# A change to a kernel

A Trainium2 kernel in raw Bass. Each change is traced through the code before it is run; then its result is given, and at the end why.

## The inputs

From the reference program:

~~~python
kernel_name = 'mk_decoder_preln_d4_seqx_r8_1f1ff6'
~~~

The reference program's inputs, by name, type and shape:

~~~text
x: float32 [8, 256, 128]
ctx_1024: float32 [8, 512, 128]
mask_BxSxS2_ik1: int32 [8, 256, 512]
mask_SxS2_ik0: int32 [256, 512]
L0_attn_wq: float32 [128, 1024]
L0_attn_wk_down: float32 [128, 64]
L0_attn_wv_down: float32 [128, 64]
L0_attn_wk_up: float32 [32, 128]
L0_attn_wv_up: float32 [32, 128]
L0_attn_wo: float32 [1024, 128]
L0_xattn_w_q: float32 [128, 128]
L0_xattn_w_k: float32 [128, 128]
L0_xattn_w_v: float32 [128, 128]
L0_xattn_w_o: float32 [128, 128]
L0_ffn_gate_w: float32 [16, 128]
L0_ffn_w1: float32 [16, 128, 512]
L0_ffn_w2: float32 [16, 512, 128]
L1_attn_Wq: float32 [8, 128, 16]
L1_attn_bq: float32 [8, 16]
L1_attn_Wk: float32 [8, 128, 16]
L1_attn_bk: float32 [8, 16]
L1_attn_Wv: float32 [8, 128, 16]
L1_attn_bv: float32 [8, 16]
L1_attn_Wc2q: float32 [8, 16, 8]
L1_attn_bc2q: float32 [8, 8]
L1_attn_Wo: float32 [128, 128]
L1_attn_bo: float32 [128]
L1_attn_g1: float32 [128]
L1_attn_beta1: float32 [128]
L1_attn_g2: float32 [128]
L1_attn_beta2: float32 [128]
L1_attn_W1: float32 [128, 512]
L1_attn_b1: float32 [512]
L1_attn_Wm: float32 [512, 8]
L1_attn_bm: float32 [8]
L1_attn_Wqo: float32 [8, 512]
L1_attn_bqo: float32 [512]
L1_attn_W2: float32 [512, 128]
L1_attn_b2: float32 [128]
L1_xattn_Wq: float32 [128, 128]
L1_xattn_bq: float32 [128]
L1_xattn_Wk: float32 [128, 128]
L1_xattn_bk: float32 [128]
L1_xattn_Wv: float32 [128, 128]
L1_xattn_bv: float32 [128]
L1_xattn_Wo: float32 [128, 128]
L1_xattn_bo: float32 [128]
L1_ffn_gate_query: float32 [16, 128]
L1_ffn_log_temp: float32 []
L1_ffn_w1: float32 [16, 128, 512]
L1_ffn_b1: float32 [16, 512]
L1_ffn_w2: float32 [16, 512, 128]
L1_ffn_b2: float32 [16, 128]
L2_attn_Wq: float32 [128, 1024]
L2_attn_Wkv: float32 [128, 512]
L2_attn_Wo: float32 [1024, 128]
L2_attn_bo: float32 [128]
L2_xattn_Wq: float32 [128, 128]
L2_xattn_bq: float32 [128]
L2_xattn_Wk: float32 [128, 128]
L2_xattn_bk: float32 [128]
L2_xattn_Wv: float32 [128, 128]
L2_xattn_bv: float32 [128]
L2_ffn_gate_w: float32 [8, 128]
L2_ffn_expert_gate: float32 [8, 352, 128]
L2_ffn_expert_up: float32 [8, 352, 128]
L2_ffn_expert_down: float32 [8, 128, 352]
L2_ffn_shared_gate: float32 [352, 128]
L2_ffn_shared_up: float32 [352, 128]
L2_ffn_shared_down: float32 [128, 352]
L3_attn_Wa: float32 [3072, 128]
L3_attn_Wout_w: float32 [128, 1024]
L3_attn_Wout_b: float32 [128]
L3_xattn_Wq: float32 [128, 128]
L3_xattn_bq: float32 [128]
L3_xattn_Wk: float32 [128, 128]
L3_xattn_bk: float32 [128]
L3_xattn_Wv: float32 [128, 128]
L3_xattn_bv: float32 [128]
L3_xattn_Wo: float32 [128, 128]
L3_xattn_bo: float32 [128]
L3_ffn_router_w: float32 [32, 128]
L3_ffn_router_b: float32 [32]
L3_ffn_weights1: float32 [32, 128, 32]
L3_ffn_bias1: float32 [32, 32]
L3_ffn_weights2: float32 [32, 32, 128]
L3_ffn_bias2: float32 [32, 128]
~~~

## The kernel

This version passes the check below. Parts that the changes do not touch are left out, as marked.

~~~python
import concourse.bass as bass
from concourse import mybir
from concourse.alu_op_type import AluOpType as ALU
from contextlib import ExitStack
import numpy as np
F32 = mybir.dt.float32
BF16 = mybir.dt.bfloat16
I32 = mybir.dt.int32
U32 = mybir.dt.uint32
ACT = mybir.ActivationFunctionType
AX = mybir.AxisListType.X
P = 128
B = 8
S = 256
QT = S // P
NT = B * QT
KX = 512
# ... lines 18 to 23 stand in the diff
RING = 8
BANK = 512
MASKED_FINITE = -1e9
MASKED = -1e30
# ... lines 28 to 31 left out
        self.sem, self.per_pass = sem, per_pass
    def after(self, b, k):
        return b * self.per_pass + (k + 1)
def wait_step(eng, step, b, k):
    eng.wait_ge(step.sem, step.after(b, k))
class Semaphores:
    def __init__(self, nc, ctx, prefix):
        self.nc, self.ctx, self.prefix, self.used, self.steps = nc, ctx, prefix, [], []
    def __call__(self, name):
        self.used.append(self.ctx.enter_context(self.nc.semaphore(self.prefix + name)))
        return self.used[-1]
    def step(self, name, per_pass):
        self.steps.append(Step(self(name), per_pass))
        return self.steps[-1]
    def start(self, eng):
        for step in self.steps:
            eng.sem_inc(step.sem, 1)
    def clear(self):
        numbers = sorted(s.num for s in self.used)
        runs = []
        for n in numbers:
            if runs and runs[-1][1] == n:
                runs[-1][1] = n + 1
            else:
                runs.append([n, n + 1])
        with self.nc.Block() as block:
            @block.sync
            def _(sp):
                for first, end in runs:
                    sp.sem_clear(range(first, end))
class Ahead:
    def __init__(self, nc, ctx, name, kept, w):
        self.kept, self.used, self.w, self.tiles, self.loads, self.own = kept, 0, w, {}, [], True
        self.sem = ctx.enter_context(nc.semaphore(name + "_weights_ahead"))
    def take(self, name, shape, source=None, loaded=True):
# ... lines 67 to 74 left out
        if loaded:
            self.loads.append((view, self.w[name] if source is None else source))
# ... lines 77 to 81 left out
def plan_cross(a, cfg):
# ... lines 83 to 85 left out
    for b in range(2):
        a.loads.append((a.tiles["src"][:, b, :], a.w["ctxT"][b]))
# ... lines 88 to 94 left out
def plan_rows(a, cfg):
    nkc, heads, kd = cfg["kchunks"], cfg["chunks"] * P // cfg["kd"], cfg["kd"]
# ... lines 97 to 131 left out
def attention(nc, x_sb, const, w, cfg, ahead):
    H, hd, nkeys = cfg["heads"], cfg["hd"], cfg["nkeys"]
# ... lines 134 to 142 left out
    nkt = nkeys // P
    vcols = cfg["vcols"]
    small = hd < 32
    gh = 4 if small else hpc
    groups = H // gh
    hpu = 1 if nkeys == KX else 2
# ... lines 149 to 156 left out
    with ExitStack() as ctx:
        sb = lambda n, s, d=F32: ctx.enter_context(nc.sbuf_tensor(cfg["name"] + n, s, d))
        ps = lambda n, s, d=F32: ctx.enter_context(nc.psum_tensor(cfg["name"] + n, s, d))
        sem = Semaphores(nc, ctx, cfg["name"])
# ... lines 161 to 189 left out
        sources = ahead.tiles["src"]
        def source(par):
            return sources[:, par if small else 0, :] if cross else xT[:]
        if small:
# ... lines 194 to 205 stand in the diff
        v = sb("v", [P, 2, nkt, H, 32]) if small else sb("v", [P, 2, nkt, vcols])
        mx = sb("mx", [P, QT, H])
        mrest = sb("mrest", [P, 2, QT, H])
        mparts = sb("mparts", [P, QT, 8, 16], BF16)
# ... lines 210 to 224 left out
        items = [("x", None, "act")]
# ... lines 226 to 240 left out
        first_s = len(items)
        halves = 2 if H > 1 else 1
        half_of = lambda h: h // (H // halves)
# ... lines 244 to 249 stand in the diff
                items += [("m", half_of(h), "dve")]
        if small:
            items += [("norm", 0, "dve"), ("norm", 1, "dve"), ("headsT", 0, "act")]
# ... lines 253 to 255 left out
        stage = [0 if n < early else later.get(it[0], 1) for n, it in enumerate(items)]
        full = [sem.step(f"full_{st}_", max(1, stage.count(st))) for st in range(5)]
        took = {(who, st): sem.step(f"{who}_took_{st}_", max(1, sum(i[2] == who and stage[n] == st for n, i in enumerate(items))))
                for who in ("act", "dve") for st in range(5)}
        def item(kind, which=0):
            return [n for n, i in enumerate(items) if i[0] == kind][which]
        def made(eng, b, n):
            wait_step(eng, full[stage[n]], b, sum(stage[m] == stage[n] for m in range(n + 1)))
        def taken(eng, b, n):
            key = (items[n][2], stage[n])
# ... lines 266 to 271 stand in the diff
        qm_done = sem.step("qm_done", H)
# ... lines 273 to 283 stand in the diff
        mask_steps = sem.step("mask_steps", 4 + QT)
        m_steps = sem.step("m_steps", 5 * halves)
        t_full = sem.step("t_full", units)
# ... lines 287 to 298 left out
        def outputs(g, par):
# ... lines 300 to 302 left out
        def two_back(eng, step, b):
            if not (isinstance(b, int) and b == 0):
                wait_step(eng, step, b - 1, 0)
        def order_by_parts():
            front = [("ln", 0), ("ln_rest", 0)]
            for n, it in enumerate(items):
                if it[0] == "m":
                    front.append(("negate", it[1]))
                front.append(("item", n))
            m_first = front.index(("item", item("m")))
            if halves == 2:
                front.remove(("item", item("m", 1)))
                front.insert(m_first + M_LATER, front.pop(m_first))
            rear, g, unread = [], 0, []
            for u in range(units + 4):
                if u < units:
                    rear.append(("scores", u))
                if u == 1:
                    rear.append(("project", 0))
                if u == 2:
                    rear.append(("add", 0))
                rear += [("outputs", k) for k in unread]
                unread = []
                while g < groups and last_unit(g) + 2 <= u:
                    rear.append(("values", g))
                    unread.append(g)
                    g += 1
            both = []
            for i, (kind, k) in enumerate(rear):
                both.append((kind, k, -1 if kind in ("project", "add") else 0))
                if halves == 2 and i == M1_AT:
                    both.append(("item", item("m", 1), 0))
                places = max(1, len(rear) * 9 // 10)
# ... lines 336 to 358 stand in the diff
        furthest = 2 if small else 1
        rounds = (B - 1 - furthest) // 2
        order = [(k, off) for kind, k, off in both if kind == "item"]
        bank_of, before = {}, {}
        for pos, (n, off) in enumerate(order):
# ... lines 364 to 370 left out
        def previous(n, b):
            last_n, back = before[n]
            steps = 0
            while isinstance(b, int) and not 0 <= b - back < B:
                last_n, back = before[last_n][0], back + before[last_n][1]
                steps += 1
                if steps > 2 * len(items):
                    return None, 0
            return last_n, back
        def passes(eng, emit):
# ... lines 381 to 392 left out
                    for kind, k, off in both:
                        emit(kind, k, i * 2 + (c + off), (c + off) % 2)
            for seq in range(2 * rounds + 1, B + 1):
# ... lines 396 to 409 stand in the diff
                sem.start(sp)
                if ahead.own:
                    ahead.load(sp)
# ... lines 413 to 415 left out
                if small:
                    sp.dma_start(one_rows[:].rearrange("(p k) -> p k", k=P), const["ones_bf"][0:H * nkeys // P, :]).then_inc(
                        ones_stored, 16)
                    sp.wait_ge(ones_stored, 16)
                    for par in range(2):
                        for i in range(3):
                            sp.dma_start(k_stack[MAX_ROW + i:MAX_ROW + i + 1, par].rearrange("a h k -> a (h k)"),
                                         one_rows[:].rearrange("(a k) -> a k", a=1)).then_inc(ones_in, 16)
                def step(kind, k, b, par):
                    if kind == "ln" and isinstance(b, int) and b < 2:
                        ahead.loaded(sp)
                        sp.sem_inc(src_loaded.sem, 16)
                    elif kind == "ln" and cross:
                        back = 2 if small else 1
                        if not (isinstance(b, int) and b < back):
                            taken(sp, b - back, item("v", -1))
                        sp.dma_start(source(par), w["ctxT"][bass.ds(b, 1)].rearrange("a p k -> p (a k)")).then_inc(
                            src_loaded.sem, 16)
                        if mask_each:
                            wait_step(sp, mask_steps, b, 0)
# ... lines 436 to 447 stand in the diff
                        taken(sp, b, k)
                        sp.dma_start(m_dram[half].rearrange("i h k -> (i h) k"), m_rows[0:3 * H, half, 0]).then_inc(
                            m_stored[half].sem, 16)
                        wait_step(sp, m_stored[half], b, 16)
                        sp.dma_start(q_stack[MAX_ROW:MAX_ROW + 3, par, heads], m_dram[half][:, heads]).then_inc(
                            m_stacked[half].sem, 16)
                    if kind == "stack":
# ... lines 455 to 470 stand in the diff
            def _(pool):
                pool.memset(m_rows[:], 0.0).then_inc(ready, 1)
                pool.memset(mparts[:], 0.0).then_inc(ready, 1)
                def step(kind, k, b, par):
                    if kind == "ln":
                        wait_step(pool, ln_done, b, QT * 2 + 1)
                        pool.tensor_tensor(rstd[:], mean_var[:, :, 1], const["minus_half"][:, 0:QT],
                                           ALU.pow).then_inc(ln_pool.sem, 1)
# ... lines 479 to 486 stand in the diff
                        taken(pool, b, item("k"))
                        split(pool, "k", k_split, b)
                    if kind == "item" and rope and items[k][0] in "qk":
                        if k == 1:
                            two_back(pool, t_full, b)
                        taken(pool, b, k)
                        for j in range(2):
                            r = slice(64 * j, 64 * j + 64)
                            is_q = items[k][0] == "q"
                            out = qm[r, par, cfg["pairs"][items[k][1]][j], :] if is_q else kT[r, par, items[k][1], :]
                            pool.tensor_tensor(out, turned[r, k % 2, 0, :], turned[r, k % 2, 1, :],
                                               ALU.add).then_inc((qm_done if is_q else k_turned).sem, 1)
                passes(pool, step)
            @block.vector
            def _(dve):
                def masks_and_ready():
                    dve.wait_ge(ready, n_ready)
                    ahead.loaded(dve)
                    if masked and not mask_each:
                        dve.wait_ge(mask_loaded, 32)
                        for m, made_of in enumerate((mask_q[:], mask_k[:, 0])):
# ... lines 508 to 510 left out
                def step(kind, k, b, par):
                    if kind == "ln":
# ... lines 513 to 520 left out
                    if kind == "ln_rest":
                        wait_step(dve, ln_pool, b, 1)
                        wait_step(dve, full[stage[0]], b, 0)
                        for t in range(QT):
                            dve.tensor_scalar(xn[:, t, :], x_sb[:, bass.ds(b * QT + t, 1), :], mean_var[:, t, 0:1],
                                              rstd[:, t:t + 1], ALU.subtract, ALU.mult).then_inc(ln_done.sem, 1)
                        if mask_each:
                            wait_step(dve, masks_in, b, 16)
                            two_back(dve, t_full, b)
                            for m, dst in enumerate((mask_q[:], mask_k[:, par])):
# ... lines 531 to 540 left out
                    if kind == "split" and isinstance(b, int) and b == 0:
                        taken(dve, b, item("q8"))
                        split(dve, "q", q_split, b)
                        masks_and_ready()
                    if kind == "item" and items[k][2] == "dve":
# ... lines 546 to 548 left out
                        made(dve, b, n)
                        if kind == "q" and mask_each:
                            taken(dve, b, item("some"))
                            two_back(dve, t_full, b)
                            dve.scalar_tensor_tensor(qm[:, par, 0, :], bank[:, 0:S], b_q[:], some_row[:], ALU.add,
                                                     ALU.mult).then_inc(took_sem(n), 1)
                        elif kind in ("q", "k"):
                            if kind == "q" and a >= 2:
                                wait_step(dve, qm_done, b, 2 * (a - 1))
                            elif kind == "q":
# ... lines 559 to 606 left out
                    if kind == "negate":
# ... lines 608 to 616 left out
                        dve.scalar_tensor_tensor(mrest[:, 0, :, hs], mx[:, :, hs], -1.0, mparts[:, :, 0, hs], ALU.mult,
                                                 ALU.subtract).then_inc(m_steps.sem, 1)
# ... lines 619 to 621 left out
                        dve.tensor_tensor(mrest[:, 1, :, hs], mrest[:, 0, :, hs], mparts[:, :, 1, hs], ALU.subtract).then_inc(m_steps.sem, 1)
# ... lines 623 to 645 left out
            def _(act):
                def step(kind, k, b, par):
                    if kind == "item" and items[k][2] == "act":
# ... lines 649 to 681 left out
                        elif kind == "k":
# ... lines 683 to 687 left out
                            if qk_bias:
                                act.activation(k_out, bank[:, 0:nkeys], ACT.Identity, bias=b_k[:]).then_inc(
                                    took_sem(n), 1)
                            else:
                                act.activation(k_out, bank[:, 0:nkeys], ACT.Copy).then_inc(took_sem(n), 1)
# ... lines 693 to 715 left out
                    if kind == "outputs" and small:
# ... lines 717 to 719 left out
                        act.activation(oT[:, k, :], outputs(k, par)[:, 0, :], ACT.Copy).then_inc(o_done.sem, 1)
                passes(act, step)
            @block.tensor
            def _(pe):
                def step(kind, k, b, par):
                    if kind == "item":
                        n, it = k, items[k]
                        kind, a = it[0], it[1]
                        last_n, back = previous(n, b)
                        if last_n is not None:
                            taken(pe, b - back, last_n)
# ... lines 731 to 735 left out
                        elif kind == "some":
# ... lines 737 to 740 left out
                        elif kind == "norm":
# ... lines 742 to 744 left out
                        elif kind == "headsT":
                            taken(pe, b, item("norm", 1))
# ... lines 747 to 749 left out
                        elif kind == "lat":
                            taken(pe, b, item("x"))
                            pe.matmul(bank[0:64, 0:S], w_k[:], xT[:], start=True, stop=True)
                            last = pe.matmul(bank[0:64, S:2 * S], w_v[:], xT[:], start=True, stop=True)
                        elif kind in ("q", "q8"):
                            taken(pe, b, item("x"))
                            if isinstance(b, int) and b == 0:
# ... lines 757 to 761 left out
                        elif kind == "k":
                            if cross:
                                wait_step(pe, src_loaded, b, 16)
                            if latent:
                                taken(pe, b, item("lat"))
                                last = pe.matmul(bank[:, 0:S], k_up[:, a, :], lat[:, 0, :], start=True, stop=True)
                            else:
                                last = pe.matmul(bank[:, 0:nkeys], w_k[:, a * P:(a + 1) * P], source(par), start=True, stop=True)
# ... lines 770 to 772 left out
                        elif kind == "v":
# ... lines 774 to 784 left out
                        elif kind == "m":
# ... lines 786 to 789 left out
                        else:
                            h, qt = a
                            if n == first_s:
                                late = [m for m in range(n) if items[m][2] == "act" and stage[m] == 1] if not small else []
                                if late:
                                    taken(pe, b, late[-1])
                                if rope:
                                    wait_step(pe, k_turned, b, 2 * nkc)
# ... lines 798 to 807 stand in the diff
                                last = pe.matmul(out, queries[:, t * P:(t + 1) * P], keys[:, 0:seen_keys], start=True,
                                                 stop=small or not masked)
                                if masked and not small:
# ... lines 811 to 815 left out
                    if kind == "scores":
                        u = k
                        if u % (units // halves) == 0:
                            half = u // (units // halves)
                            if small and isinstance(b, int) and b == 0 and u == 0:
# ... lines 821 to 825 left out
                            else:
                                taken(pe, b, item("m", half))
                        if u >= 2:
# ... lines 829 to 834 stand in the diff
                                out = ps_t[:, u % 2, j * hcols + col:j * hcols + col + nq]
                                queries = q_stack[0:STACK, par, h, :] if small else qm[:, par, h, :]
                                keys = k_stack[0:STACK, par, h, :] if small else kT[:, par, cfg["kchunk"](h), :]
                                last = pe.matmul(out, keys[:, t * P:(t + 1) * P], queries[:, q0:q0 + nq], start=True,
# ... lines 839 to 849 left out
                    if kind in ("values", "values_first", "values_second"):
                        g = k
                        key_tiles = {"values": range(nkt), "values_first": (0, 1), "values_second": (2, 3)}[kind]
# ... lines 853 to 858 left out
                        elif not small and g == 1:
                            wait_step(pe, x_done, b, 0)
                        elif not small:
                            wait_step(pe, o_done, b, max(0, g - 1))
                        for i, (col, t, q0, nq) in enumerate(pieces):
                            if small and i not in key_tiles:
                                continue
                            for j in range(gh):
# ... lines 867 to 870 left out
                                if small:
                                    val, rows = v[:, par, t, h, :], slice(32 * j, 32 * j + 32)
                                else:
                                    hv = cfg["vhead"](h)
                                    val, rows = v[:, par, t, hv * hd:(hv + 1) * hd], slice(hd * j, hd * j + hd)
                                last = pe.matmul(outputs(g, par)[rows, 0, q0:q0 + nq], val, prob, start=(i == 0),
                                                 stop=(i == len(pieces) - 1), skip_group_check=True)
                        if not small:
                            for i, (col, t, q0, nq) in enumerate(pieces):
                                for j in range(gh):
# ... lines 881 to 884 left out
                                    last = pe.matmul(outputs(g, par)[hd * j:hd * j + hd, 1, q0:q0 + nq], const["ones"][:, 0:hd], prob,
                                                     start=(i == 0), stop=(i == len(pieces) - 1), skip_group_check=True)
                        if kind != "values_first":
                            last.then_inc(pv_done.sem, 1)
                    if kind == "project":
                        if small:
                            taken(pe, b, item("headsT"))
                            if isinstance(b, int) and b == B - 1:
# ... lines 893 to 899 left out
                        for t in range(QT):
                            if small:
                                last = pe.matmul(outputs(groups, par)[:, 0, t * P:(t + 1) * P], headsT[:, t * P:(t + 1) * P],
                                                 w_o[:, 0, :], start=True, stop=True)
                                continue
                            for g in range(groups):
                                last = pe.matmul(outputs(groups, par)[:, 0, t * P:(t + 1) * P], oT[:, g, t * P:(t + 1) * P],
# ... lines 907 to 910 left out
def attention_rows(nc, x_sb, const, w, cfg, ahead, follow):
# ... lines 912 to 914 left out
    GROUPS = R // RS
# ... lines 916 to 929 left out
    def put(kind, b, k=0):
# ... lines 931 to 934 left out
    for u in range(-2 * U, B * U + 2 * U + 1):
        b, part = divmod(u, U)
        first, second = cfg["slots"][part]
# ... lines 938 to 940 left out
        for kind, k, off in first:
# ... lines 942 to 949 left out
        for kind, k, off in second:
# ... lines 951 to 955 left out
    items = [o for o in order if o[0] in consumer]
# ... lines 957 to 967 left out
    with ExitStack() as ctx:
        sb = lambda n, s, d=F32: ctx.enter_context(nc.sbuf_tensor(name + n, s, d))
        ps = lambda n, s, d=F32: ctx.enter_context(nc.psum_tensor(name + n, s, d))
        sem = Semaphores(nc, ctx, name)
# ... lines 972 to 990 left out
        kT = sb("kT", [P, 2, nkc, S])
# ... lines 992 to 1044 left out
        with nc.Block() as block:
# ... lines 1046 to 1081 left out
            def _(dve):
                if rope:
                    ahead.loaded(dve)
                for o in order:
# ... lines 1086 to 1099 left out
                    if kind == "ln_rest":
# ... lines 1101 to 1103 left out
                        for t in range(QT):
                            dve.tensor_scalar(xn[:, t, :], x_sb[:, b * QT + t, :], mean_var[:, t, 0:1], rstd[:, t:t + 1],
                                              ALU.subtract, ALU.mult).then_inc(ln_done, 1)
# ... lines 1107 to 1185 left out
            def _(pe):
                ahead.loaded(pe)
                for o in order:
# ... lines 1189 to 1209 left out
                    if kind in ("q", "k"):
                        wait_taken(pe, ("x", b, 0))
                        plain, quarter = (w_q, w_qr if rope else None) if kind == "q" else (w_k, w_kr if rope else None)
# ... lines 1213 to 1279 left out
def attention_masked(nc, x_sb, const, w, name, ahead):
    KT = KX // P
# ... lines 1282 to 1286 left out
    def put(kind, b, k=0):
# ... lines 1288 to 1301 left out
    items = [o for o in order if o[0] in consumer]
# ... lines 1303 to 1307 left out
    with ExitStack() as ctx:
        sb = lambda n, s, d=F32: ctx.enter_context(nc.sbuf_tensor(name + n, s, d))
        ps = lambda n, s, d=F32: ctx.enter_context(nc.psum_tensor(name + n, s, d))
        sem = Semaphores(nc, ctx, name)
# ... lines 1312 to 1319 left out
        qT, kT, v = sb("qT", [P, 2, S]), sb("kT", [P, 2, KX]), sb("v", [P, 2, KT, P])
# ... lines 1321 to 1341 left out
        with nc.Block() as block:
# ... lines 1343 to 1367 left out
            def _(dve):
                for o in order:
# ... lines 1370 to 1383 left out
                    if kind == "ln_rest":
# ... lines 1385 to 1387 left out
                        for t in range(QT):
                            dve.tensor_scalar(xn[:, t, :], x_sb[:, b * QT + t, :], mean_var[:, t, 0:1], rstd[:, t:t + 1],
                                              ALU.subtract, ALU.mult).then_inc(ln_done, 1)
# ... lines 1391 to 1413 left out
            def _(act):
                for o in order:
# ... lines 1416 to 1427 left out
                    if kind == "k":
# ... lines 1429 to 1431 left out
                        act.activation(kT[:, par, :], ps_m[:], ACT.Identity, bias=b_k[:]).then_inc(took["act"], 1)
# ... lines 1433 to 1444 left out
            def _(pe):
                for o in order:
# ... lines 1447 to 1469 left out
                    if kind == "scores":
# ... lines 1471 to 1475 left out
                        pe.matmul(ps_s[:, u % 4, :], qT[:, par, k * P:(k + 1) * P], kT[:, par, :], start=True, stop=True).then_inc(s_full, 1)
# ... lines 1477 to 1496 left out
        sb = lambda n, s, d=F32: ctx.enter_context(nc.sbuf_tensor(name + n, s, d))
        sem = Semaphores(nc, ctx, name)
# ... lines 1499 to 1545 left out
def ffn_argmax_experts(nc, x_sb, const, w, cfg):
    E, HID = 32, 32
    CH = E * HID // P
    NB = NT * P // BANK
# ... lines 1550 to 1552 left out
    HALF = NT // 2
    BARRED = 1e30
    with ExitStack() as ctx:
        sb = lambda n, s, d=F32: ctx.enter_context(nc.sbuf_tensor(cfg["name"] + n, s, d))
        sem = Semaphores(nc, ctx, cfg["name"])
# ... lines 1558 to 1757 left out
def ffn_routed_experts(nc, x_sb, const, w, cfg, follow):
    E, HID, TOP = 8, 352, 2
    parts = [(0, P), (P, P), (2 * P, HID - 2 * P)]
# ... lines 1761 to 1763 left out
    SPARE = (TOP * NT * P + E * (TILE - 1)) // TILE
    PLACES = SPARE * TILE
    WIDE = P + 1
# ... lines 1767 to 1770 left out
    with ExitStack() as ctx:
        sb = lambda n, s, d=F32: ctx.enter_context(nc.sbuf_tensor(cfg["name"] + n, s, d))
        sem = Semaphores(nc, ctx, cfg["name"])
# ... lines 1774 to 1786 left out
        steps = sb("steps", [P, E, E])
# ... lines 1788 to 1798 left out
        slots = sb("slots", [P, 2 * SPARE, WIDE])
# ... lines 1800 to 1826 left out
        with nc.Block() as block:
# ... lines 1828 to 1884 left out
            def _(dve):
# ... lines 1886 to 1984 left out
                def find_homes(g):
                    part = slice(2 * g * LOAD_PART, 2 * min(SPARE, (g + 1) * LOAD_PART))
                    dve.wait_ge(slots_in[g], 16)
                    dve.tensor_scalar(home_f[:, 0, part], slots[:, part, P], 0.0, 1e6, ALU.is_equal, ALU.mult).then_inc(homes, 1)
                    dve.wait_ge(homes, 3 * g + 1)
                    dve.scalar_tensor_tensor(home_f[:, 1, part], slots[:, part, P], -1.0, home_f[:, 0, part], ALU.add, ALU.add).then_inc(
# ... lines 1991 to 2114 left out
def ffn_capacity_experts(nc, x_sb, const, w, cfg, follow):
    E, HID = 16, 512
# ... lines 2117 to 2119 left out
    HALF = CAP // 2
    PART, Y_RING, LN_PART = 4, 4, NT // 2
    PT = PLACES // P
    with ExitStack() as ctx:
        sb = lambda n, s, d=F32: ctx.enter_context(nc.sbuf_tensor(cfg["name"] + n, s, d))
        sem = Semaphores(nc, ctx, cfg["name"])
# ... lines 2126 to 2133 left out
        small = sb("small", [P, 6, NT])
# ... lines 2135 to 2141 left out
        slots = sb("slots", [HALF, 2 * E, P + 1])
# ... lines 2143 to 2167 left out
        with nc.Block() as block:
# ... lines 2169 to 2208 left out
            def _(dve):
# ... lines 2210 to 2265 left out
                def find_homes(g):
                    part = slice(2 * g * PART, 2 * (g + 1) * PART)
                    dve.wait_ge(slots_in[g], 16)
                    dve.tensor_scalar(home_f[:, 0, part], slots[:, part, P], 0.0, 1e6, ALU.is_equal, ALU.mult).then_inc(homes, 1)
                    dve.wait_ge(homes, 3 * g + 1)
                    dve.scalar_tensor_tensor(home_f[:, 1, part], slots[:, part, P], -1.0, home_f[:, 0, part], ALU.add, ALU.add).then_inc(
# ... lines 2272 to 2368 left out
def ffn_choosing_experts(nc, x_sb, const, w, cfg, follow):
    E, HID, CAP, ROUNDS = 16, 512, int(S * 2.0 / 16), 6
# ... lines 2371 to 2375 left out
    with ExitStack() as ctx:
        sb = lambda n, s, d=F32: ctx.enter_context(nc.sbuf_tensor(cfg["name"] + n, s, d))
        sem = Semaphores(nc, ctx, cfg["name"])
# ... lines 2379 to 2424 left out
        with nc.Block() as block:
# ... lines 2426 to 2464 left out
            def _(dve):
# ... lines 2466 to 2476 left out
                with dve.Fori(0, ROUNDS) as r:
                    dve.tensor_reduce(tok_small[:, 0], by_token[:], AX, ALU.max).then_inc(tok_dve.sem, 1)
                    wait_step(dve, tok_dve, r, 1)
                    dve.tensor_tensor(lowered[:], by_token[:], spread(tok_small[:, 0]), ALU.subtract).then_inc(tok_dve.sem, 1)
# ... lines 2481 to 2483 left out
                    dve.tensor_tensor(by_token[:], lowered[:], spread(tok_small[:, 2]), ALU.subtract).then_inc(tok_dve.sem, 1)
# ... lines 2485 to 2489 left out
                    dve.tensor_scalar(by_pair[:], ps[:, 1, 0:S], pair_small[:, 0:1], pair_small[:, 3:4], ALU.subtract,
                                      ALU.subtract).then_inc(pair_dve.sem, 1)
# ... lines 2492 to 2615 left out
def attention_fidelity(nc, x_sb, y_all, const, w, name, tail_loads, tail_loaded, ahead, follow):
    H, HD, NQ = 8, 16, 8
    PAIRS, GROUPS, RING3 = H // 2, 2, 3
    HALF, TILT, SIN_PART, EPS_COS = 0.5, 0.1, 10.0, 1e-8
# ... lines 2620 to 2628 left out
    def put(kind, b, k=0):
# ... lines 2630 to 2678 left out
    items = [o for o in order if o[0] in consumer]
# ... lines 2680 to 2690 left out
    with ExitStack() as ctx:
        sb = lambda n, s, d=F32: ctx.enter_context(nc.sbuf_tensor(name + n, s, d))
        ps = lambda n, s, d=F32: ctx.enter_context(nc.psum_tensor(name + n, s, d))
        sem = Semaphores(nc, ctx, name)
# ... lines 2695 to 2701 left out
        qT, kT = sb("qT", [P, RING3, GROUPS, S]), sb("kT", [P, RING3, GROUPS, S])
# ... lines 2703 to 2744 left out
        def wide_banks(o):
            first = wide_number[o] % 2 * 2
# ... lines 2747 to 2758 left out
        with nc.Block() as block:
# ... lines 2760 to 2835 left out
            def _(dve):
# ... lines 2837 to 2839 left out
                for o in order:
# ... lines 2841 to 2851 left out
                    if kind == "ln_rest":
# ... lines 2853 to 2856 left out
                        for t in range(QT):
                            dve.tensor_scalar(xn[:, t, :], x_sb[:, b * QT + t, :], mean_var[:, t, 0:1], rstd[:, t:t + 1],
                                              ALU.subtract, ALU.mult).then_inc(ln_done, 1)
# ... lines 2860 to 3103 left out
def fidelity_tail_weights(nc, ctx, w, name, ahead):
    FF, NQ = 512, 8
    FC = FF // P
    sb = lambda n, s: ctx.enter_context(nc.sbuf_tensor(name + n, s, F32))
    sem = Semaphores(nc, ctx, name)
# ... lines 3109 to 3115 left out
def fidelity_tail(nc, x_sb, y_all, const, t, name):
    NQ, FC, NB = 8, 4, NT // 4
# ... lines 3118 to 3120 left out
    with ExitStack() as ctx:
        sb = lambda n, s: ctx.enter_context(nc.sbuf_tensor(name + n, s, F32))
        ps = lambda n, s: ctx.enter_context(nc.psum_tensor(name + n, s, F32))
        sem = t["semaphores"]
# ... lines 3125 to 3128 left out
        qm, turns, whole = sb("qm", [P, NT, NQ]), sb("turns", [P, NT * NQ]), sb("whole", [P, NT * NQ])
        folded, neg = sb("folded", [P, NT * NQ]), sb("neg", [P, NT * NQ])
        tanh, cosine = sb("tanh", [P, NT, NQ]), sb("cosine", [P, NT, NQ])
        qe, qeT, quarter = sb("qe", [P, NT, 32]), sb("qeT", [P, NB, P]), sb("quarter", [P, 1])
# ... lines 3133 to 3140 left out
        STEPS = 2 * TB + 1
        tiles = lambda i: slice(i * TB, (i + 1) * TB)
        row = lambda i: t["rows"][:, i:i + 1, :].broadcast_to([P, TB, P])
        with nc.Block() as block:
            @block.gpsimd
            def _(pool):
# ... lines 3147 to 3150 left out
                pool.memset(quarter[:], float(np.pi / 2)).then_inc(cleared, 1)
                pool.wait_ge(t["sem"], LOADED)
# ... lines 3153 to 3168 left out
            def _(dve):
                def statistics(src, which, i):
                    first = (which * NB + i) * STEPS
                    for a in range(i * TB, (i + 1) * TB):
                        dve.bn_stats(stats[:, a, :], src[:, a, :]).then_inc(stat_steps, 1)
                    dve.wait_ge(stat_steps, first + TB)
# ... lines 3175 to 3177 left out
                    dve.wait_ge(stat_steps, first + 2 * TB)
                    dve.tensor_scalar(mean_var[:, which, tiles(i), 1], mean_var[:, which, tiles(i), 1], EPS, None,
                                      ALU.add).then_inc(stat_steps, 1)
                def normalize(dst, src, which, i):
                    dve.wait_ge(powered, which * NB + i + 1)
                    for a in range(i * TB, (i + 1) * TB):
                        dve.tensor_scalar(dst[:, a, :], src[:, a, :], mean_var[:, which, a, 0:1], rstd[:, which, a:a + 1],
                                          ALU.subtract, ALU.mult).then_inc(normed, 1)
# ... lines 3186 to 3197 left out
                dve.tensor_scalar(turns[:], flat(qm[:]), 0.125, None, ALU.mult).then_inc(q_steps, 1)
# ... lines 3199 to 3201 left out
                dve.scalar_tensor_tensor(folded[:], whole[:], ROUND, turns[:], ALU.subtract, ALU.subtract).then_inc(q_steps, 1)
# ... lines 3203 to 3231 left out
            def _(act):
                act.wait_ge(t["sem"], LOADED)
# ... lines 3234 to 3238 left out
                act.activation(qm[:].rearrange("p t c -> p (t c)"), ps_q[:, 0:NT * NQ], ACT.Copy).then_inc(q_out, 1)
                act.wait_ge(q_out, 1)
                act.activation(tanh[:], qm[:], ACT.Tanh).then_inc(tanh_done, 1)
                act.wait_ge(q_steps, 6)
                act.wait_ge(cleared, 4)
                act.activation(cosine[:].rearrange("p t c -> p (t c)"), folded[:], ACT.Sin, scale=float(-2 * np.pi),
                               bias=quarter[:]).then_inc(cos_done, 1)
# ... lines 3246 to 3249 left out
                pe.wait_ge(t["sem"], LOADED)
# ... lines 3251 to 3295 left out
        sem = Semaphores(nc, own, "start_")
# ... lines 3297 to 3313 left out
def decoder(nc, x, out, const_in, layers):
    experts = {"L0f": ffn_capacity_experts, "L1f": ffn_choosing_experts, "L2f": ffn_routed_experts, "L3f": ffn_argmax_experts}
    with ExitStack() as ctx:
        x_sb = ctx.enter_context(nc.sbuf_tensor("x_sb", [P, NT, P], F32))
        kept = {"a": ctx.enter_context(nc.sbuf_tensor("kept_a", [P, KEPT_A], F32)),
                "x": ctx.enter_context(nc.sbuf_tensor("kept_x", [P, KEPT_X], F32))}
# ... lines 3320 to 3354 left out
        with nc.semaphore("stored") as stored, nc.Block() as block:
# ... lines 3356 to 3408 left out
def layouts(I):
# ... lines 3410 to 3424 left out
    pairs=L2_PAIRS
# ... lines 3426 to 3484 left out
ROWS={
 'L0a':dict(chunks=2,kd=32,causal=True,latent=True,scale=128**-0.5,q_scale=1.0,kchunks=2,vcols=64,s_banks=4,m_banks=1,kchunk=lambda c:c,
   vhead=lambda c,j:c,q_to="act",k_to="dve",v_to="act",copies=("act","dve"),group=2,
   slots=[([("v",0,0)],[("y",0,-2),("y",1,-2)]),([("x",0,1)],[("ln",0,2)]),([("q",0,1)],[]),([("k",0,1)],[("ln_rest",0,2)])]),
 'L2a':dict(chunks=8,kd=64,rope=True,out_bias=True,kchunks=2,vcols=256,s_banks=3,m_banks=2,q_scale=1.0,kchunk=lambda c:c//4,
   vhead=lambda c,j:L2_PAIRS[c][j]//4,q_to="dve",k_to="dve",v_to="act",copies=("act","act"),
   slots=[([("x",0,1)],[("k",0,1)]),([("q",0,1)],[("k",1,1)]),([("q",1,1)],[("y",0,-1)]),([("q",2,1)],[("v",0,1)]),
          ([("q",3,1)],[("y",1,-1)]),([("q",4,1)],[("q",5,1)]),([("q",6,1)],[("ln",0,2)]),([("q",7,1)],[("ln_rest",0,2)])]),
 'L3a':dict(chunks=8,kd=64,causal=True,out_bias=True,kchunks=8,vcols=1024,s_banks=3,m_banks=2,q_scale=-64**-0.5,kchunk=lambda c:c,
   vhead=lambda c,j:2*c+j,q_to="act",k_to="dve",v_to="dve",copies=("act","dve"),
   slots=[([("x",0,1)],[]),([("q",0,1)],[("k",0,1)]),([("v",0,1)],[("y",0,-1)]),([("q",1,1)],[("k",1,1)]),
          ([("v",1,1)],[("y",1,-1)]),([("q",2,1)],[("k",2,1)]),([("q",3,1)],[("k",3,1),("ln",0,2)]),([("v",2,1)],[("v",3,1),("ln_rest",0,2)])]),
}
def kernel(**inputs):
# ... lines 3499 to 3502 left out
    def dram(name, a):
        arrays[name] = np.ascontiguousarray(a)
        return nc.dram_tensor(name, arrays[name].shape, mybir.dt.from_np(arrays[name].dtype), kind="ExternalInput").ap()
# ... lines 3506 to 3517 left out
~~~

## The check

Each version is built for the chip and then run in the instruction-level simulator with its race detector on. The run must end, and the outputs must be finite and agree with the reference within bounds. A version can fail by a data race, a semaphore race, a deadlock, NaN or inf, wrong values, a read of memory that it has not written, or a refusal by the build. The simulator fills memory that was never written with NaN and refuses most reads of bytes that still belong to an earlier tile.

## Change 1, to the kernel above

~~~diff
--- before.py
+++ after.py
@@ -18,6 +18,7 @@
 EPS = 1e-5
 QUARTER = 4
 MAX_ROW = 72
+TOP_ROWS = 48
 STACK = MAX_ROW + 3
 M_LATER = 2
 M1_AT = 1
@@ -194,12 +195,14 @@
             whole = {"q": sb("q_whole", [P, S]), "k": sb("k_whole", [P, nkeys])}
             rest = {"q": sb("q_rest", [P, S]), "k": sb("k_rest", [P, nkeys])}
             parts = {"q": sb("q_parts", [P, 3, S], BF16), "k": sb("k_parts", [P, 3, nkeys], BF16)}
-            q_dram = nc.dram_tensor(cfg["name"] + "q_dram", [5, P, S], BF16)
-            k_dram = nc.dram_tensor(cfg["name"] + "k_dram", [3, P, nkeys], BF16)
+            q_dram = nc.dram_tensor(cfg["name"] + "q_dram", [2, 6, P, S], BF16)
+            k_dram = nc.dram_tensor(cfg["name"] + "k_dram", [2, 6, P, nkeys], BF16)
             m_dram = nc.dram_tensor(cfg["name"] + "m_dram", [2, 3, H, S], BF16)
             one_rows = nc.dram_tensor(cfg["name"] + "one_rows", [H * nkeys], BF16)
             q_stack = sb("q_stack", [P, 2, H, S], BF16)
             k_stack = sb("k_stack", [P, 2, H, nkeys], BF16)
+            q_top = sb("q_top", [P, H // 2, S], BF16)
+            k_top = sb("k_top", [P, H // 2, nkeys], BF16)
         else:
             qm = sb("qm", [P, 2, H, S])
             kT = sb("kT", [P, 2, nkc, nkeys])
@@ -244,6 +247,8 @@
         for h in range(H):
             if hpu == 2:
                 items += [("s", (h, None), "dve")]
+            elif small:
+                items += [("s", (h // 2 * 2, h % 2), "dve"), ("s", (h // 2 * 2 + 1, h % 2), "dve")]
             else:
                 items += [("s", (h, 0), "dve"), ("s", (h, 1), "dve")]
             if (h + 1) % (H // halves) == 0:
@@ -266,6 +271,8 @@
             wait_step(eng, took[key], b, sum((items[m][2], stage[m]) == key for m in range(n + 1)))
         def took_sem(n):
             return took[items[n][2], stage[n]].sem
+        def last_top(quarter):
+            return max(n for n, i in enumerate(items) if i[0] == "s" and i[1][0] // QUARTER == quarter)
         src_loaded = sem.step("src_loaded", 16)
         ln_done = sem.step("ln_done", 3 * QT + 1)
         ln_pool = sem.step("ln_pool", 1)
@@ -273,11 +280,12 @@
         if small:
             q_split = sem.step("q_split", 4)
             k_split = sem.step("k_split", 4)
-            q_stored = sem.step("q_stored", 32)
-            k_stored = sem.step("k_stored", 16)
+            q_stored = sem.step("q_stored", 48)
+            k_stored = sem.step("k_stored", 48)
             m_stored = [sem.step(f"m_stored_{j}_", 16) for j in range(halves)]
             m_stacked = [sem.step(f"m_stacked_{j}_", 16) for j in range(halves)]
             stacked = [sem.step(f"stacked_{j}_", 6 * 16) for j in range(H // QUARTER)]
+            tops_in = [sem.step(f"tops_in_{j}_", 4 * 16) for j in range(H // QUARTER)]
         k_turned = sem.step("k_turned", 2 * nkc)
         v_added = sem.step("v_added", nkt)
         masks_in = sem.step("masks_in", 16)
@@ -336,23 +344,23 @@
                 both += [(f[0], f[1], 1) for j, f in enumerate(front) if min(j * places // len(front), len(rear) - 1) == i]
             return both
         def order_by_slots():
-            after_scores = {0: [("negate", 1, 0)], 1: [("ln", 0, 2)], 3: [("outputs", 3, -1)], 7: [("outputs", 0, 0)],
+            after_scores = {0: [("negate", 1, 0)], 1: [("ln", 0, 2)], 2: [("stack", 0, 1)], 4: [("stack", 1, 1)],
+                            6: [("stack", 2, 1)], 9: [("stack", 3, 1)], 3: [("outputs", 3, -1)], 7: [("outputs", 0, 0)],
                             8: [("negate", 0, 1)], 12: [("outputs", 1, 0)], 15: [("outputs", 2, 0)]}
             between = {2: [("values_second", 3, -1)], 3: [("item", item("m", 1), 0)], 4: [("item", item("q8"), 2)],
                        5: [("item", item("k"), 2)], 6: [("values_second", 0, 0), ("item", item("norm", 0), -1)],
                        7: [("item", item("norm", 1), -1)], 8: [("item", item("headsT"), -1)], 9: [("project", 0, -1)],
                        10: [("values_first", 1, 0)], 11: [("values_second", 1, 0)], 14: [("values_second", 2, 0)]}
-            at_end = {1: [("ln_rest", 0, 2), ("stack", 3, 1), ("values_first", 3, -1)], 2: [("item", item("x"), 2)],
+            at_end = {1: [("ln_rest", 0, 2), ("tops", 3, 1), ("values_first", 3, -1)], 2: [("item", item("x"), 2)],
                       3: [("item", item("v"), 1)], 5: [("split", 0, 2), ("values_first", 0, 0)], 9: [("add", 0, -1)],
-                      10: [("item", item("m", 0), 1)], 11: [("stack", 0, 2)], 12: [("stack", 1, 2)], 13: [("stack", 2, 2), ("values_first", 2, 0)]}
+                      10: [("item", item("m", 0), 1)], 11: [("tops", 0, 2)], 12: [("tops", 1, 2)], 13: [("tops", 2, 2), ("values_first", 2, 0)]}
             first = {a: n for n, (kind, a, who) in enumerate(items) if kind == "s"}
             slots = []
             for u in range(units):
                 slots.append(("scores", u, 0))
                 slots += after_scores.get(u, [])
-                slots.append(("item", first[u, 0], 1))
+                slots += [("item", first[u // 2 * 2 + j, u % 2], 1) for j in range(2)]
                 slots += between.get(u, [])
-                slots.append(("item", first[u, 1], 1))
                 slots += at_end.get(u, [])
             return slots
         both = order_by_slots() if small else order_by_parts()
@@ -396,14 +404,15 @@
                 straight(seq)
         def split(eng, name, steps, b):
             x, r, part = whole[name], rest[name], parts[name]
+            large, small_part = (0, 2) if name == "q" else (2, 0)
             zero = const["zero"][:].broadcast_to(list(x.shape))
-            eng.tensor_tensor(part[:, 0, :], x[:], zero, ALU.add).then_inc(steps.sem, 1)
+            eng.tensor_tensor(part[:, large, :], x[:], zero, ALU.add).then_inc(steps.sem, 1)
             wait_step(eng, steps, b, 1)
-            eng.tensor_tensor(r[:], x[:], part[:, 0, :], ALU.subtract).then_inc(steps.sem, 1)
+            eng.tensor_tensor(r[:], x[:], part[:, large, :], ALU.subtract).then_inc(steps.sem, 1)
             wait_step(eng, steps, b, 2)
             eng.tensor_tensor(part[:, 1, :], r[:], zero, ALU.add).then_inc(steps.sem, 1)
             wait_step(eng, steps, b, 3)
-            eng.tensor_tensor(part[:, 2, :], r[:], part[:, 1, :], ALU.subtract).then_inc(steps.sem, 1)
+            eng.tensor_tensor(part[:, small_part, :], r[:], part[:, 1, :], ALU.subtract).then_inc(steps.sem, 1)
         with nc.Block() as block:
             @block.sync
             def _(sp):
@@ -436,12 +445,16 @@
                             sp.dma_start(mask_in[:], w["masks"][bass.ds(b, 1)].rearrange("a p m k -> p (a m) k")).then_inc(
                                 masks_in.sem, 16)
                     if kind == "split":
+                        for quarter in stacked + tops_in:
+                            two_back(sp, quarter, b)
                         wait_step(sp, q_split, b, 4)
-                        sp.dma_start(q_dram[0:3].rearrange("i p k -> p i k"), parts["q"][:]).then_inc(q_stored.sem, 16)
-                        sp.dma_start(q_dram[3:5].rearrange("i p k -> p i k"), parts["q"][:, 0:2, :]).then_inc(
-                            q_stored.sem, 16)
+                        for first, last, taken_from in ((0, 3, 0), (3, 5, 0), (5, 6, 0)):
+                            sp.dma_start(q_dram[par, first:last].rearrange("i p k -> p i k"),
+                                         parts["q"][:, taken_from:taken_from + last - first, :]).then_inc(q_stored.sem, 16)
                         wait_step(sp, k_split, b, 4)
-                        sp.dma_start(k_dram[:].rearrange("i p k -> p i k"), parts["k"][:]).then_inc(k_stored.sem, 16)
+                        for first, last, taken_from in ((0, 3, 0), (3, 5, 1), (5, 6, 2)):
+                            sp.dma_start(k_dram[par, first:last].rearrange("i p k -> p i k"),
+                                         parts["k"][:, taken_from:taken_from + last - first, :]).then_inc(k_stored.sem, 16)
                     if kind == "item" and small and items[k][0] == "m":
                         half = items[k][1]
                         heads = slice(H // halves * half, H // halves * (half + 1))
@@ -455,16 +468,30 @@
                         heads = slice(QUARTER * k, QUARTER * (k + 1))
                         if not (isinstance(b, int) and b < 2):
                             wait_step(sp, t_full, b - 2, QUARTER * (k + 1))
-                        wait_step(sp, q_stored, b, 32)
+                        wait_step(sp, q_stored, b, 48)
                         for a in range(3):
                             sp.dma_start(q_stack[24 * a:24 * a + 24, par, heads],
-                                         q_dram[a:a + 3].rearrange("i (d h) k -> (i d) h k", h=H)[:, heads]
+                                         q_dram[par, a:a + 3].rearrange("i (d h) k -> (i d) h k", h=H)[:, heads]
                                          ).then_inc(stacked[k].sem, 16)
-                        wait_step(sp, k_stored, b, 16)
+                        wait_step(sp, k_stored, b, 48)
                         for a in range(3):
                             sp.dma_start(k_stack[24 * a:24 * a + 24, par, heads],
-                                         k_dram[:].rearrange("i (d h) k -> (i d) h k", h=H)[:, heads]
+                                         k_dram[par, 0:3].rearrange("i (d h) k -> (i d) h k", h=H)[:, heads]
                                          ).then_inc(stacked[k].sem, 16)
+                    if kind == "tops":
+                        if not (isinstance(b, int) and b < 1):
+                            made(sp, b - 1, last_top(k))
+                        pairs = slice(QUARTER // 2 * k, QUARTER // 2 * (k + 1))
+                        wait_step(sp, q_stored, b, 48)
+                        for j in range(2):
+                            sp.dma_start(q_top[64 * j:64 * j + TOP_ROWS, pairs],
+                                         q_dram[par].rearrange("i (d n j) k -> j (i d) n k", n=H // 2, j=2)[j][:, pairs]
+                                         ).then_inc(tops_in[k].sem, 16)
+                        wait_step(sp, k_stored, b, 48)
+                        for j in range(2):
+                            sp.dma_start(k_top[64 * j:64 * j + TOP_ROWS, pairs],
+                                         k_dram[par].rearrange("i (d n j) k -> j (i d) n k", n=H // 2, j=2)[j][:, pairs]
+                                         ).then_inc(tops_in[k].sem, 16)
                 if cross:
                     passes(sp, step)
             @block.gpsimd
@@ -479,8 +506,8 @@
                         if isinstance(b, int) and b == 0:
                             pool.memset(v[:], 1.0).then_inc(ready, 1)
                     if kind == "split":
-                        for quarter in stacked:
-                            wait_step(pool, quarter, b, 0)
+                        wait_step(pool, q_stored, b, 0)
+                        wait_step(pool, k_stored, b, 0)
                         if not (isinstance(b, int) and b == 0):
                             taken(pool, b, item("q8"))
                             split(pool, "q", q_split, b)
@@ -798,10 +825,15 @@
                                     wait_step(pe, qm_done, b, H)
                             if isinstance(b, int) and b == 0 and n == first_s:
                                 pe.wait_ge(ready, n_ready)
+                            if small and h % 2 == 0:
+                                other, other_back = previous(n + 1, b)
+                                if other is not None:
+                                    taken(pe, b - other_back, other)
                             if small and h % QUARTER == 0 and qt == 0:
-                                wait_step(pe, stacked[h // QUARTER], b, 6 * 16)
-                            queries = q_stack[0:MAX_ROW, par, h, :] if small else qm[:, par, h, :]
-                            keys = k_stack[0:MAX_ROW, par, h, :] if small else kT[:, par, cfg["kchunk"](h), :]
+                                wait_step(pe, tops_in[h // QUARTER], b, 4 * 16)
+                            half_rows = slice(64 * (h % 2), 64 * (h % 2) + TOP_ROWS)
+                            queries = q_top[half_rows, h // 2, :] if small else qm[:, par, h, :]
+                            keys = k_top[half_rows, h // 2, :] if small else kT[:, par, cfg["kchunk"](h), :]
                             for t in ([qt] if qt is not None else range(QT)):
                                 seen_keys = P * (t + 1) if causal else nkeys
                                 out = bank[:, 0:seen_keys] if qt is not None else bank[:, S * t:S * t + seen_keys]
@@ -829,6 +861,8 @@
                             wait_step(pe, exp_done, b, u - 1)
                         else:
                             wait_step(pe, exp_done, b, 0)
+                        if small and u % QUARTER == 0:
+                            wait_step(pe, stacked[u // QUARTER], b, 6 * 16)
                         for j in range(hpu):
                             h = u * hpu + j
                             for col, t, q0, nq in pieces:
~~~

### Trace

1. The diff, hunk by hunk.
 - Adds `TOP_ROWS = 48`.
 - `q_dram`/`k_dram` become `[2, 6, P, .]`; new SBUF tiles `q_top` and `k_top`, single-buffered.
 - For `small`, the `s` items are reordered into even/odd head pairs with the same `qt`.
 - New helper `last_top(quarter)`.
 - `q_stored` and `k_stored` become 48 per pass; new `tops_in[j]`, 64 per pass.
 - `order_by_slots`: `stack` moves to offset 1 at u=2, 4, 6, 9; `tops` takes its old places; the `s` pair comes together.
 - `split`: the k parts are stored in reverse order.
 - SP `split`: `two_back` on `stacked + tops_in`, then six DMAs to DRAM.
 - SP `stack` reads `[par]`; new SP `tops`.
 - Pool `split`: the waits on `stacked` are replaced by waits on `q_stored` and `k_stored`.
 - PE `s` items read `q_top`/`k_top`, wait `tops_in`, and also wait for the neighbour's bank. PE `scores` now waits `stacked`.

2. Does the arithmetic still form the product? For q, parts are (l, m, s), and the slices (0:3), (0:2), (0:1) give `q_dram` = l, m, s, l, m, l. For k, parts are (s, m, l), and slices 0:3, 1:3, 2:3 give s, m, l, m, l, l. The pairs are ls, mm, sl, lm, ml, ll: the six leading terms. The stack takes q rows l,m,s / m,s,l / s,l,m against k rows s,m,l three times, which gives all nine terms. The values agree.

3. Shapes: the tops rearrange `(d n j)` with n=8, j=2 has d=8 for P=128, and six parts make 48 rows, equal to `TOP_ROWS`. Rows 0–47 and 64–111 are written and exactly those are read by `half_rows`. Head h is n=h//2, j=h%2, which matches `q_top[half_rows, h // 2, :]`. Operands start at partitions 0 and 64, both listed row tile starts. No unwritten row is read.

4. Item order against counts: items go (0,0),(1,0),(0,1),(1,1). Slots at u=0 emit `first[0,0]`, `first[1,0]`; at u=1 `first[0,1]`, `first[1,1]`; at u=15 `first[14,1]`, `first[15,1]`. The order of `made`/`taken` counts is therefore the issue order. `n + 1` of an even head is its odd partner, and PE waits for that partner's old bank before starting the pair. The bank allocation lines are left out; the printed wait asks only for an earlier item, so no cycle is visible.

5. Is `q_top` overwritten too early? `tops` k for b waits `made(sp, b - 1, last_top(k))`, the full count after head 4k+3, qt 1. For k=0 this is u=3 at offset 1, while the load sits at u=11 at offset 2. Closed. That same wait also follows PE's wait on `tops_in[k]` for b-1, so only one pass of `tops_in[k]` is outstanding at a time.

6. `q_dram[par]`: split b overwrites what b-2 used. `two_back(sp, quarter, b)` waits `after(b-1, 0)` = (b-1)·96+1 for `stacked`, which by count means passes 0 to b-2 have finished. As a count it is right. Whether the count identifies those increments depends on which later ones may be in flight.

7. `parts` are rewritten by Pool after `wait_step(pool, q_stored, b, 0)`, i.e. all 48·b increments plus the start one. SP issues q_stored for b only after `q_split` of b, so earlier DMAs are awaited first. This semaphore is clean.

8. Now `stacked[0]`. Can the DMAs of two batches be outstanding together? Before the change, Pool waited `wait_step(pool, quarter, b, 0)` on every `stacked` before splitting b, and SP waited `q_split` of b before it could stack b. So stack b-1 was complete before stack b was issued. That wait has gone.

9. What replaces it? Take the first trips. Stack 0 of b=0 is issued in the trip where offset 1 is batch 0, at u=2. Split of b=1 follows at u=5, and `two_back` there asks for after(0,0)=1, already met by `sem.start`. Stack 0 of b=1 comes in the next trip at u=2, and has no `t_full` wait because `b < 2`. Between the two SP meets: `tops` 0–2 of b=1, waiting `made` on batch 0's `s` items; the `m` step, waiting `m_stored`; `ln`, waiting v; and `tops` 3 of b=1 at u=1, waiting `made(0, last_top(3))`. The `s` items now wait `tops_in`, no longer `stacked`, so none of these is a wait for the increments of the six DMAs of stack 0, b=0.

10. Who does wait for them? PE at scores u=0 of b=0: `wait_step(pe, stacked[u // QUARTER], b, 6 * 16)`, value 97. That instruction is in the same trip as stack 0 of b=1, on another engine, with no edge making SP wait for it. SP may issue the six DMAs of b=1 while PE is still short of 97. Increments of b=1 can then meet a wait meant for b=0.

11. Does the queue close it? The Trainium skill's DMA page says completion is not FIFO per issuing engine, and that two DMAs in flight sharing one semaphore can satisfy a wait before the earlier one has landed. So issue order on SP is no ordering here.

12. A middle trip, b=4: stack 0 waits `t_full` of batch 2. `tops` 3 waits for `s` items of batch 3, which run at the end of batch 2's scores on PE. That proves `stacked` of batch 2, not of batch 3. Batch 3's wait is PE's scores u=0 in the same trip. The gap therefore recurs. The SP `two_back` of split at u=5 is also exposed: it comes after stack 0 and stack 1 of the following batch were issued, on the same semaphores.

13. Remaining: `q_stack` contents are protected by `t_full` of b-2 and two `par` halves, so the write itself does not overlap an older read. New SBUF is 4 KiB + 8 KiB per partition; the total cannot be formed from the printed lines.

14. Weighing: products, layouts, `q_top` reuse and DRAM reuse close by count. What stays open is `stacked[0]` (and `[1]`): the wait for one batch can be met by the next batch's DMA increments once Pool's wait on `stacked` is gone. On ordinary timing the old DMAs land long before, so the values would probably be right, but the race detector looks at order. The forecast is a semaphore race; some doubt remains for left-out waits and how the detector treats one DMA queue.

Verdict before the run: it fails with a semaphore race (chance of passing: 27 in 100).

### Result

The version failed with a semaphore race.

~~~text
SemaphoreRace: SP (I-2372) increments semaphore 159:L0x_stacked_0_ from 97 to 113 and is not ordered after PE (I-4783)'s wait for it >= 97, which can be met by SP (I-2290) (incremented it to 17), SP (I-2291) (incremented it to 33), SP (I-2292) (incremented it to 49), SP (I-2294) (incremented it to 65), SP (I-2295) (incremented it to 81), SP (I-2296) (incremented it to 97) and also by SP (I-2291) (incremented it to 33), SP (I-2292) (incremented it to 49), SP (I-2294) (incremented it to 65), SP (I-2295) (incremented it to 81), SP (I-2296) (incremented it to 97) and this update: on hardware the wait may pass after either.
~~~

## Trying a fix

Steps 8 to 10 found this: SP's I-2372, 97 to 113, belongs to batch 1's `stack` 0; PE's I-4783 waits at 97 for batch 0's six DMAs. SP needs its own wait for the earlier pass before stacking. Every quarter gets it, which also makes `two_back` in `split` exact.

~~~diff
--- before.py
+++ after.py
@@ -469,4 +469,5 @@
                         if not (isinstance(b, int) and b < 2):
                             wait_step(sp, t_full, b - 2, QUARTER * (k + 1))
+                        wait_step(sp, stacked[k], b, 0)
                         wait_step(sp, q_stored, b, 48)
                         for a in range(3):
~~~

The wait asks for 96·b + 1, the start increment plus all earlier passes, so batch b's increments follow every increment PE counted for b-1. Those DMAs were issued earlier by SP itself, so no cycle arises, and no count or space changes. `tops_in` is already closed by `made`, `q_stored` by the waits in `tops`. The remaining risk is a second fault in the new bank waits or left-out lines. Chance of passing: 85 in 100.

The patched version passed the check.

The run confirms that SP's wait for each quarter's earlier passes removes the reported race; the patched version was not run on a chip. It cures the fault by order and keeps the rest of the change. SP's later work queues behind that wait. No run tested the wait on one quarter alone, so its need at quarters 2 and 3 is not proven.

## Why change 1 failed

An increment that a wait did not count is safe when it is ordered after that wait or after the increments that the wait counted; here it was ordered after neither. The message names the missing order and the mix of increments that can meet the wait, and the Trainium skill's DMA page reports stale reads on trn2 when two in-flight DMAs share a semaphore. Whether a chip would let PE read `q_stack` or `k_stack` before all rows land in this kernel was not run. Before the change, Pool's wait on every `stacked` ahead of `split` protected these lines.

The trace in hindsight. The forecast was right; steps 8 to 10 decided it, and they hold. Recounted: `two_back` at b=2 comes too late for `stack` 0 and 1 of b=1 but ahead of `stack` 2 and 3 at u=6 and 9, so step 14's "`stacked[0]` (and `[1]`)" fits the middle trips. For the last batch no later split exists, so `stacked[2]` and `[3]` are likely exposed too; `passes` is partly left out (not run). Step 12's second exposure, at `two_back`, is gone in the patched version. Step 14's "probably be right" on values was a guess that the result does not settle. Its doubt about one DMA queue is settled for these increments: the detector took no order between them from it.

To carry over. When a wait is moved or dropped, check for each shared semaphore that the next batch's increments are still ordered after the wait on the previous batch's count, or after the increments which that wait counts.
